# A change to a kernel

A Trainium2 kernel in Tile. Each change is traced through the code before it is run; then its result is given, and at the end why.

## The kernel

This version passes the check below. Lines that stand in the diff are not repeated here, as marked.

~~~python
# ... lines 1 to 3 stand in the diff
import concourse.tile as tile
from concourse import mybir
from concourse.masks import make_identity
from concourse._compat import with_exitstack
F32 = mybir.dt.float32
F16 = mybir.dt.float16
F8 = mybir.dt.float8e5
AF = mybir.ActivationFunctionType
ALU = mybir.AluOpType
PSUM = bass.MemoryType.PSUM
DRAM = bass.MemoryType.DRAM
C = 96
HD = 576
S = 56
NT = S * S
HA = 192
HF = 384
R = 14
NS = S // R
W = R * S
NK = 4
NB2 = W // 2
SK = 2 * S
EPS = 1e-5
TAPS = [(0, 0)] + [(a, b) for a in (-1, 0, 1) for b in (-1, 0, 1) if (a, b) != (0, 0)]
def dft_constants():
    n = np.arange(S, dtype=np.float64)
    def quad(c, s):
        return np.stack([np.stack([c, s], 1), np.stack([-s, c], 1)], 0)
    a = 2 * np.pi * np.outer(n, n) / S
    wa = quad(np.cos(a), -np.sin(a)).transpose(0, 1, 3, 2).reshape(SK, SK)
    wc = quad(np.cos(a), np.sin(a)).transpose(0, 1, 3, 2).reshape(SK, SK)
    wb = np.zeros((SK + 2, S, SK))
    wd = np.zeros((SK, S, S))
    for j in range(S):
        b = 2 * np.pi * np.outer(n, j + S * n) / NT
        wb[:SK, j] = quad(np.cos(b), -np.sin(b)).reshape(SK, SK) / S
        wd[:S, j] = np.cos(b) / S
        wd[S:, j] = -np.sin(b) / S
    wb[SK, :, :S] = 1.0
    wb[SK + 1, :, S:] = 1.0
    return {
        "wa": wa.astype(np.float32),
        "wb": wb.reshape(SK + 2, S * SK).astype(np.float32),
        "wc": wc.astype(np.float32),
        "wd": wd.reshape(SK, S * S).astype(np.float32),
    }
@with_exitstack
def tile_kernel(ctx: ExitStack, tc: tile.TileContext, d: dict, out: bass.AP):
    nc = tc.nc
    x = d["x"]
    nimg = x.shape[0]
    const = ctx.enter_context(tc.tile_pool(name="const", bufs=1))
    ps2 = ctx.enter_context(tc.tile_pool(name="ps2", bufs=3, space=PSUM))
    pso = ctx.enter_context(tc.tile_pool(name="pso", bufs=1, space=PSUM))
    dram = ctx.enter_context(tc.tile_pool(name="scratch", bufs=2, space=DRAM))
    def psum():
        return ps2.tile([128, 2, 512], F32, name="ps", tag="ps")
    def cst(shape, name, dt=F32):
        return const.tile(shape, dt, name=name, tag=name)
    def rsqrt(o, v, tmp):
        nc.vector.reciprocal(tmp, v)
        nc.scalar.activation(o, tmp, AF.Sqrt)
        nc.vector.tensor_mul(tmp, o, o)
        nc.vector.tensor_mul(tmp, tmp, v)
        nc.vector.tensor_scalar(tmp, tmp, -0.5, 1.5, ALU.mult, ALU.add)
        nc.vector.tensor_mul(o, o, tmp)
    ident = cst([128, 128], "ident")
    make_identity(nc, ident)
    mean_w = cst([C, C], "mean_w")
    nc.vector.memset(mean_w, 1.0 / C)
    w1T = cst([C, HD], "w1T")
    nc.sync.dma_start(out=w1T, in_=d["w1T"])
    w2T = cst([128, NK + 1, C], "w2T")
    nc.sync.dma_start(
        out=w2T[:, 0:NK, :], in_=d["w2T"][0 : NK * 128, :].rearrange("(k p) c -> p k c", p=128)
    )
    for o in (0, 64):
        nc.sync.dma_start(out=w2T[o : o + 64, NK, :], in_=d["w2T"][NK * 128 :, :])
    wdw = cst([128, NK + 1, 9], "wdw")
    nc.sync.dma_start(out=wdw, in_=d["wdw"])
    watt = cst([C + 1, HA], "watt")
    nc.sync.dma_start(out=watt[0:C, :], in_=d["a_w1T"])
    w2a = cst([C, 2, C], "w2a")
    nc.sync.dma_start(out=w2a, in_=d["a_w2T"].rearrange("(k p) c -> p k c", p=C))
    ri = cst([SK, HA], "ri")
    nc.sync.dma_start(out=ri[0:S, :], in_=d["rd"].partition_broadcast(S))
    nc.sync.dma_start(out=ri[S:SK, :], in_=d["id"].partition_broadcast(S))
    wa = cst([SK, SK], "wa")
    nc.sync.dma_start(out=wa, in_=d["wa"])
    wc = cst([SK, SK], "wc")
    nc.sync.dma_start(out=wc, in_=d["wc"])
    wb = cst([SK + 2, S, SK], "wb")
    nc.sync.dma_start(out=wb.rearrange("p k m -> p (k m)"), in_=d["wb"])
    wd = cst([SK, S, S], "wd")
    nc.sync.dma_start(out=wd.rearrange("p k m -> p (k m)"), in_=d["wd"])
    sb1 = cst([128, 2, NK + 1], "sb1")
    sbd = cst([128, 2, NK + 1], "sbd")
    b2c = cst([C, 1], "b2c")
    b2a = cst([C, 1], "b2a")
    w1q = cst([C, HF], "w1q", F8)
    w2q = cst([128, 3, C], "w2q", F8)
    b1q = cst([128, 3], "b1q")
    b2q = cst([C, 1], "b2q")
    diag = cst([128, 9, 128], "diag")
    with tc.tile_pool(name="setup", bufs=1) as sp:
        def row(name, n, p):
            t = sp.tile([p, n], F32, name=f"row_{name}")
            nc.sync.dma_start(out=t, in_=d[name].partition_broadcast(p))
            return t
        def scale_of(g, v, shape, name):
            s = sp.tile(shape, F32, name=f"s_{name}")
            tmp = sp.tile(shape, F32, name=f"t_{name}")
            nc.vector.tensor_scalar_add(v, v, EPS)
            rsqrt(s, v, tmp)
            nc.vector.tensor_mul(s, s, g)
            return s
        def shift_of(o, b, m, s, shape, name):
            tmp = sp.tile(shape, F32, name=f"h_{name}")
            nc.vector.tensor_mul(tmp, m, s)
            nc.vector.tensor_sub(o, b, tmp)
        vec = sp.tile([128, 8, NK + 1], F32, name="vec")
        nc.sync.dma_start(out=vec, in_=d["bn"])
        for at, sb, nm in ((0, sb1, "1"), (4, sbd, "d")):
            shape = [128, NK + 1]
            s = scale_of(vec[:, at, :], vec[:, at + 3, :], shape, nm)
            nc.vector.tensor_copy(sb[:, 0, :], s)
            shift_of(sb[:, 1, :], vec[:, at + 1, :], vec[:, at + 2, :], s, shape, nm)
        col = sp.tile([C, 9], F32, name="col")
        nc.sync.dma_start(out=col, in_=d["cols"])
        for at, b, nm in ((0, b2c, "c"), (4, b2a, "a")):
            s = scale_of(col[:, at : at + 1], col[:, at + 3 : at + 4], [C, 1], f"col{nm}")
            shift_of(b, col[:, at + 1 : at + 2], col[:, at + 2 : at + 3], s, [C, 1], f"col{nm}")
        s = scale_of(row("g2", C, 128), row("v2", C, 128), [128, C], "w2")
        nc.vector.tensor_mul(w2T, w2T, s.unsqueeze(1).to_broadcast([128, NK + 1, C]))
        s = scale_of(row("a_g2", C, C), row("a_v2", C, C), [C, C], "w2a")
        nc.vector.tensor_mul(w2a, w2a, s.unsqueeze(1).to_broadcast([C, 2, C]))
        s = scale_of(row("a_g1", HA, C + 1), row("a_v1", HA, C + 1), [C + 1, HA], "watt")
        nc.vector.tensor_mul(watt[0:C, :], watt[0:C, :], s[0:C, :])
        sh = sp.tile([C + 1, HA], F32, name="sh")
        shift_of(sh, row("a_b1", HA, C + 1), row("a_m1", HA, C + 1), s, [C + 1, HA], "watt")
        nc.vector.tensor_copy(watt[C : C + 1, :], sh[C : C + 1, :])
        for t, (dr, dc) in enumerate(TAPS):
            k = 3 * (dr + 1) + dc + 1
            nc.vector.tensor_scalar_mul(diag[:, t, :], ident, wdw[:, NK, k : k + 1])
        f1 = sp.tile([C, HF], F32, name="f1")
        nc.sync.dma_start(out=f1, in_=d["f_W1T"])
        nc.vector.tensor_copy(w1q, f1, saturate=False)
        f2 = sp.tile([128, 3, C], F32, name="f2")
        nc.sync.dma_start(out=f2, in_=d["f_W2T"].rearrange("(k p) c -> p k c", p=128))
        nc.vector.tensor_copy(w2q, f2, saturate=False)
        fb = sp.tile([128, 3], F32, name="fb")
        nc.sync.dma_start(out=fb, in_=d["f_b1"])
        fb8 = sp.tile([128, 3], F8, name="fb8")
        nc.vector.tensor_copy(fb8, fb, saturate=False)
        nc.vector.tensor_copy(b1q, fb8)
        fc8 = sp.tile([C, 1], F8, name="fc8")
        nc.vector.tensor_copy(fc8, col[:, 8:9], saturate=False)
        nc.vector.tensor_copy(b2q, fc8)
    lnx_ring = [cst([C + 1, R, 2, S], f"lnx{j}") for j in range(2)]
    for t in lnx_ring:
        nc.gpsimd.memset(t[C : C + 1, :, :, :], 1.0)
    yb_ring = [cst([SK + 2, 4, HA], f"yb{j}") for j in range(3)]
    for t in yb_ring:
        nc.sync.dma_start(
            out=t[SK : SK + 2, :, :], in_=d["bias"].unsqueeze(1).to_broadcast([2, 4, HA])
        )
# ... lines 171 to 183 stand in the diff
        else:
            nc.vector.tensor_copy(o, i)
    def layer_norm(write, t, width, blk, tag):
        nb = (width + 511) // 512
        per = width // nb
        n = width // blk
        ps = psum()
        for j in range(nb):
            nc.tensor.matmul(
                ps[0:C, j, 0:per], lhsT=mean_w, rhs=t[:, j * per : (j + 1) * per], start=True, stop=True
            )
        cen = w2.tile([C, width], F32, name=f"cen{tag}")
        cv = cen.rearrange("p (j w) -> p j w", j=nb)
# ... lines 197 to 206 stand in the diff
                stop=True,
            )
# ... lines 209 to 216 stand in the diff
                ps[0:C, k // nj, (k % nj) * blk : (k % nj + 1) * blk],
                lhsT=r[:, k : k + 1].to_broadcast([blk, C]),
                rhs=ident[0:blk, 0:blk],
                start=True,
# ... lines 221 to 502 stand in the diff
    def hidden(v):
        v = np.asarray(v)
        return np.concatenate([v, v[NK * 128 :]], 0).reshape((NK + 1, 128) + v.shape[1:]).swapaxes(0, 1)
    p, a, f = "L0_conv_", "L1_attn_", "L1_ffn_"
    bn = [hidden(i[p + n]) for n in ("g1", "b1", "m1", "v1", "gdw", "bdw", "mdw", "vdw")]
    cols = [i[p + n] for n in ("g2", "b2", "m2", "v2")]
    cols += [i[a + n] for n in ("bn2_gamma", "bn2_beta", "bn2_mean", "bn2_var")] + [i[f + "b2"]]
    wdw = np.asarray(i[p + "wdw"])[:, 0].swapaxes(1, 2).reshape(HD, 9)
    given = {
        "x": np.asarray(i["x"]).swapaxes(2, 3),
        "w1T": np.asarray(i[p + "w1"]).T,
        "w2T": np.asarray(i[p + "w2"]).T,
        "wdw": hidden(wdw),
        "bn": np.stack(bn, 1),
        "cols": np.stack([np.asarray(c) for c in cols], 1),
        "g2": i[p + "g2"],
        "v2": i[p + "v2"],
        "a_w1T": np.asarray(i[a + "w1"]).T,
        "a_w2T": np.asarray(i[a + "w2"]).T,
        "a_g1": i[a + "bn1_gamma"],
        "a_b1": i[a + "bn1_beta"],
        "a_m1": i[a + "bn1_mean"],
        "a_v1": i[a + "bn1_var"],
        "a_g2": i[a + "bn2_gamma"],
        "a_v2": i[a + "bn2_var"],
        "rd": np.diagonal(np.asarray(i[a + "r"])),
        "id": np.diagonal(np.asarray(i[a + "i"])),
        "bias": np.stack([np.asarray(i[a + "rb"]), np.asarray(i[a + "ib"])]),
        "f_W1T": np.asarray(i[f + "W1"]).T,
        "f_W2T": np.asarray(i[f + "W2"]).T,
        "f_b1": np.asarray(i[f + "b1"]).reshape(3, 128).T,
    }
    return {k: f32(v) for k, v in {**given, **dft_constants()}.items()}
def kernel(**inputs):
    import concourse.bacc as bacc
    from concourse.bass_utils import run_bass_kernel_spmd
    nc = bacc.Bacc("TRN2", target_bir_lowering=False, num_devices=1)
    given = layouts(inputs)
    arrays = {f"in_{k}_dram": v for k, v in given.items()}
    aps = {
        k: nc.dram_tensor(f"in_{k}_dram", v.shape, mybir.dt.from_np(v.dtype), kind="ExternalInput").ap()
        for k, v in given.items()
    }
    nimg = given["x"].shape[0]
    out = nc.dram_tensor("out_0_dram", (nimg, C, NT), F32, kind="ExternalOutput").ap()
    with tile.TileContext(nc) as tc:
        tile_kernel(tc, aps, out)
    r = run_bass_kernel_spmd(nc, [arrays], core_ids=[0])
    got = np.asarray(r.results[0]["out_0_dram"])
    return np.ascontiguousarray(got.reshape(nimg, C, S, S).swapaxes(2, 3))
~~~

## The check

Each version is built for the chip and then run in the instruction-level simulator with its race detector on. The run must end, and the outputs must be finite and agree with the reference within bounds. A version can fail by a data race, a semaphore race, a deadlock, NaN or inf, wrong values, a read of memory that it has not written, or a refusal by the build. The simulator fills memory that was never written with NaN and refuses most reads of bytes that still belong to an earlier tile. Tile gives a tile its slot at its first write; tiles of one tag take their slots in the order in which the code first writes them, while other ready work may be reordered; a deadlock over slots is found when the kernel is built.

## Change 1, to the kernel above

~~~diff
--- before.py
+++ after.py
@@ -1,3 +1,4 @@
+import itertools
 from contextlib import ExitStack
 import numpy as np
 import concourse.bass as bass
@@ -171,13 +172,9 @@
     w3 = ctx.enter_context(tc.tile_pool(name="w3", bufs=3))
     w2 = ctx.enter_context(tc.tile_pool(name="w2", bufs=2))
     w1 = ctx.enter_context(tc.tile_pool(name="w1", bufs=1))
-    count = {"lnx": 0, "yb": 0, "turn": 0}
-    def ring(tiles, key):
-        count[key] += 1
-        return tiles[count[key] % len(tiles)]
+    turns = itertools.count()
     def evacuate(o, i, relu=False):
-        count["turn"] += 1
-        if count["turn"] % 2:
+        if next(turns) % 2 == 0:
             nc.scalar.activation(o, i, AF.Relu if relu else AF.Copy)
         elif relu:
             nc.vector.tensor_relu(o, i)
@@ -197,10 +194,11 @@
         nc.vector.tensor_sub(cv, t.rearrange("p (j w) -> p j w", j=nb), ps[0:C, 0:nb, 0:per])
         sq = w1.tile([C, width], F32, name=f"sq{tag}")
         nc.scalar.activation(sq, cen, AF.Square)
-        var = ps[0:blk, 0, 496 : 496 + n]
+        yield
+        ps = psum()
         for k in range(n):
             nc.tensor.matmul(
-                ps[0:blk, 0, 496 + k : 497 + k],
+                ps[0:blk, 0, k : k + 1],
                 lhsT=sq[:, k * blk : (k + 1) * blk],
                 rhs=mean_w[:, 0:1],
                 start=True,
@@ -209,8 +207,10 @@
         v = w2.tile([blk, n], F32, name=f"v{tag}")
         r = w2.tile([blk, n], F32, name=f"r{tag}")
         tmp = w2.tile([blk, n], F32, name=f"tmp{tag}")
-        nc.vector.tensor_scalar_add(v, var, EPS)
+        nc.vector.tensor_scalar_add(v, ps[0:blk, 0, 0:n], EPS)
         rsqrt(r, v, tmp)
+        yield
+        ps = psum()
         nj = n // nb
         for k in range(n):
             nc.tensor.matmul(
@@ -221,282 +221,320 @@
                 stop=True,
             )
         write(cv, ps[0:C, 0:nb, 0:per])
+    tok, ydr, gdr, conved, projected, inverted = {}, {}, {}, set(), {}, {}
     base = [0, R - 1, 2 * R - 1, S - R - 2]
-    def conv_mix(img, t, ydr):
-        for u in range(NS // 2):
-            xs = []
-            for s in (2 * u, 2 * u + 1):
-                xt = w2.tile([C, R + 2, S], F32, name="xs")
-                nc.sync.dma_start(out=xt, in_=x[img, :, base[s] : base[s] + R + 2, :])
-                xs.append(xt)
-            ps = psum()
-            hs = w2.tile([128, R + 2, S], F32, name="hs")
-            for h in range(2):
-                s, o = 2 * u + h, 64 * h
-                for j in range(2):
-                    nc.tensor.matmul(
-                        ps[o : o + 64, j, 0:448],
-                        lhsT=w1T[:, NK * 128 :],
-                        rhs=xs[h][:, 8 * j : 8 * j + 8, :],
-                        start=True,
-                        stop=True,
-                    )
-                off = base[s] - (R * s - 1)
-                for j in range(2):
-                    lo, hi = max(8 * j + off, 0), min(8 * j + off + 8, R + 2)
-                    a, b = lo - off - 8 * j, hi - off - 8 * j
-                    nc.scalar.activation(
-                        hs[o : o + 64, lo:hi, :],
-                        ps[o : o + 64, j, a * S : b * S].rearrange("p (r c) -> p r c", c=S),
-                        AF.Relu,
-                        bias=sb1[o : o + 64, 1, NK : NK + 1],
-                        scale=sb1[o : o + 64, 0, NK : NK + 1],
-                    )
-                if off:
-                    z = 0 if off > 0 else R + 1
-                    nc.gpsimd.memset(hs[o : o + 64, z : z + 1, :], 0.0)
-            yield
-            ps = psum()
-            for j in range(2):
-                pv = ps[:, j, 0:NB2].rearrange("p (r c) -> p r c", c=S)
-                for n, (dr, dc) in enumerate(TAPS):
-                    ca, cb = max(0, -dc), S - max(0, dc)
-                    q = 7 * j + 1 + dr
-                    nc.tensor.matmul(
-                        pv[:, :, ca:cb],
-                        lhsT=diag[:, n, :],
-                        rhs=hs[:, q : q + 7, ca + dc : cb + dc],
-                        start=(n == 0),
-                        stop=(n == 8),
-                    )
-            ac = w1.tile([128, W], F32, name="ac")
-            nc.scalar.activation(
-                ac.rearrange("p (j w) -> p j w", j=2),
-                ps[:, :, 0:NB2],
-                AF.Relu,
-                bias=sbd[:, 1, NK : NK + 1],
-                scale=sbd[:, 0, NK : NK + 1],
-            )
-            yield
-            for h in range(2):
-                s = 2 * u + h
-                po = pso.tile([128, 2, 512], F32, name="po")
-                for j in range(2):
-                    nc.tensor.matmul(
-                        po[0:C, j, 0:NB2],
-                        lhsT=w2T[64 * h : 64 * h + 64, NK, :],
-                        rhs=ac[64 * h : 64 * h + 64, NB2 * j : NB2 * (j + 1)],
-                        start=True,
-                        stop=False,
-                    )
-                o = R * s - base[s]
-                for k in range(NK):
-                    ps = psum()
-                    for j in range(2):
-                        nc.tensor.matmul(
-                            ps[:, j, 0:448],
-                            lhsT=w1T[:, 128 * k : 128 * (k + 1)],
-                            rhs=xs[h][:, 8 * j : 8 * j + 8, :],
-                            start=True,
-                            stop=True,
-                        )
-                    hs = w2.tile([128, R + 2, S], F32, name="hs")
-                    nc.scalar.activation(
-                        hs.rearrange("p (j r) c -> p j (r c)", j=2),
-                        ps[:, :, 0:448],
-                        AF.Relu,
-                        bias=sb1[:, 1, k : k + 1],
-                        scale=sb1[:, 0, k : k + 1],
-                    )
-                    acc = w3.tile([128, R, S], F32, name="acc")
-                    for dr, dc in TAPS:
-                        tap = 3 * (dr + 1) + dc + 1
-                        w = wdw[:, k, tap : tap + 1]
-                        ra, rb = max(0, -(o + dr)), min(R, R + 2 - o - dr)
-                        ca, cb = max(0, -dc), S - max(0, dc)
-                        src = hs[:, ra + o + dr : rb + o + dr, ca + dc : cb + dc]
-                        dst = acc[:, ra:rb, ca:cb]
-                        if (dr, dc) == (0, 0):
-                            nc.vector.tensor_scalar_mul(dst, src, w)
-                        else:
-                            nc.vector.scalar_tensor_tensor(dst, src, w, dst, ALU.mult, ALU.add)
-                    a2 = acc.rearrange("p r c -> p (r c)")
-                    nc.scalar.activation(
-                        a2, a2, AF.Relu, bias=sbd[:, 1, k : k + 1], scale=sbd[:, 0, k : k + 1]
-                    )
-                    for j in range(2):
-                        nc.tensor.matmul(
-                            po[0:C, j, 0:NB2],
-                            lhsT=w2T[:, k, :],
-                            rhs=a2[:, NB2 * j : NB2 * (j + 1)],
-                            start=False,
-                            stop=(k == NK - 1),
-                        )
-                    yield
-                ts = t[:, W * s : W * (s + 1)]
-                nc.vector.scalar_tensor_tensor(
-                    ts.rearrange("p (j w) -> p j w", j=2),
-                    po[0:C, :, 0:NB2],
-                    b2c,
-                    xs[h][:, o : o + R, :].rearrange("p (j r) c -> p j (r c)", j=2),
-                    ALU.add,
-                    ALU.add,
-                )
-                lnx = ring(lnx_ring, "lnx")
-                def doubled(cen, fac):
-                    for j in range(2):
-                        sides = [
-                            i[:, j, :].rearrange("p (r c) -> p r c", c=S).unsqueeze(2).to_broadcast([C, R // 2, 2, S])
-                            for i in (cen, fac)
-                        ]
-                        nc.vector.tensor_mul(lnx[0:C, j * R // 2 : (j + 1) * R // 2, :, :], *sides)
-                layer_norm(doubled, ts, W, 98, "a")
-                yield
-                for g0 in range(0, R, 4):
-                    g = min(4, R - g0)
-                    ps = psum()
-                    pv = ps.rearrange("p j (q w) -> p (j q) w", w=256)
-                    for q in range(g):
-                        nc.tensor.matmul(
-                            pv[0:SK, q, 0:HA],
-                            lhsT=lnx[:, g0 + q, :, :].rearrange("p a c -> p (a c)"),
-                            rhs=watt,
-                            start=True,
-                            stop=True,
-                        )
-                    z = w2.tile([SK, 4, HA], F32, name="z")
-                    nc.vector.scalar_tensor_tensor(
-                        z[:, 0:g, :],
-                        pv[0:SK, 0:g, 0:HA],
-                        0.0,
-                        ri.unsqueeze(1).to_broadcast([SK, g, HA]),
-                        ALU.max,
-                        ALU.mult,
-                    )
-                    ps = psum()
-                    for j in range(g // 2):
-                        nc.tensor.matmul(
-                            ps[0:SK, j, 0 : 2 * HA],
-                            lhsT=wa,
-                            rhs=z[:, 2 * j : 2 * j + 2, :],
-                            start=True,
-                            stop=True,
-                        )
-                    ya = w2.tile([SK, 4 * HA], F32, name="ya")
-                    nc.scalar.activation(
-                        ya[:, 0 : g * HA].rearrange("p (j w) -> p j w", w=2 * HA),
-                        ps[0:SK, 0 : g // 2, 0 : 2 * HA],
-                        AF.Copy,
-                    )
-                    n2 = R * s + g0
-                    nc.sync.dma_start(
-                        out=ydr[:, n2 * HA : (n2 + g) * HA], in_=ya[:, 0 : g * HA]
-                    )
-                    yield
-    def spectrum(ydr, gdr):
-        yv = ydr.rearrange("(k r) (n h) -> k (r n) h", r=2, h=HA)
-        for kg in range(S // 4):
-            yb = ring(yb_ring, "yb")
-            nc.sync.dma_start(
-                out=yb[0:SK, :, :], in_=yv[4 * kg : 4 * kg + 4].rearrange("k p h -> p k h")
-            )
-            ps = psum()
-            pv = ps.rearrange("p j (q w) -> p (j q) w", w=256)
-            for q in range(4):
-                nc.tensor.matmul(
-                    pv[0:SK, q, 0:HA], lhsT=wb[:, 4 * kg + q, :], rhs=yb[:, q, :], start=True, stop=True
-                )
-            v = w2.tile([SK, 4, HA], F32, name="v")
-            evacuate(v, pv[0:SK, :, 0:HA], relu=True)
-            ps = psum()
+    xs, ac, po = {}, {}, {}
+    def load_strip(img, s):
+        xs[img, s] = w3.tile([C, R + 2, S], F32, name="xs")
+        nc.sync.dma_start(out=xs[img, s], in_=x[img, :, base[s] : base[s] + R + 2, :])
+    def last_channels(img, u):
+        hs = w2.tile([128, R + 2, S], F32, name="hs")
+        ps = psum()
+        for h in range(2):
+            s, o = 2 * u + h, 64 * h
+            if (img, s) not in xs:
+                load_strip(img, s)
             for j in range(2):
                 nc.tensor.matmul(
-                    ps[0:SK, j, 0 : 2 * HA], lhsT=wc, rhs=v[:, 2 * j : 2 * j + 2, :], start=True, stop=True
+                    ps[o : o + 64, j, 0:448],
+                    lhsT=w1T[:, NK * 128 :],
+                    rhs=xs[img, s][:, 8 * j : 8 * j + 8, :],
+                    start=True,
+                    stop=True,
                 )
-            gc = w2.tile([SK, 4 * HA], F32, name="gc")
-            evacuate(gc.rearrange("p (j w) -> p j w", j=2), ps[0:SK, :, 0 : 2 * HA])
-            nc.sync.dma_start(out=gdr[:, 4 * kg * HA : 4 * (kg + 1) * HA], in_=gc)
-            yield
-    def mix_ffn(img, t, gdr):
-        NW = 8 * S
-        gv = gdr.rearrange("(n r) (k h) -> n (r k) h", r=2, h=HA)
-        for ng in range(S // 8):
-            ps = psum()
-            for half in range(2):
-                n0 = 8 * ng + 4 * half
-                gd = w3.tile([SK, 4, HA], F32, name="gd")
-                nc.sync.dma_start(out=gd, in_=gv[n0 : n0 + 4].rearrange("n p h -> p n h"))
-                for q in range(4):
-                    for c in range(2):
-                        at = (4 * half + q) * S
-                        nc.tensor.matmul(
-                            ps[0:C, c, at : at + S],
-                            lhsT=gd[:, q, C * c : C * (c + 1)],
-                            rhs=wd[:, n0 + q, :],
-                            start=True,
-                            stop=True,
-                        )
-            y = w2.tile([C, 2, NW], F32, name="y")
-            evacuate(y, ps[0:C, :, 0:NW])
-            ps = psum()
+            off = base[s] - (R * s - 1)
+            for j in range(2):
+                lo, hi = max(8 * j + off, 0), min(8 * j + off + 8, R + 2)
+                a, b = lo - off - 8 * j, hi - off - 8 * j
+                nc.scalar.activation(
+                    hs[o : o + 64, lo:hi, :],
+                    ps[o : o + 64, j, a * S : b * S].rearrange("p (r c) -> p r c", c=S),
+                    AF.Relu,
+                    bias=sb1[o : o + 64, 1, NK : NK + 1],
+                    scale=sb1[o : o + 64, 0, NK : NK + 1],
+                )
+            if off:
+                z = 0 if off > 0 else R + 1
+                nc.gpsimd.memset(hs[o : o + 64, z : z + 1, :], 0.0)
+        yield
+        ps = psum()
+        for j in range(2):
+            pv = ps[:, j, 0:NB2].rearrange("p (r c) -> p r c", c=S)
+            for n, (dr, dc) in enumerate(TAPS):
+                ca, cb = max(0, -dc), S - max(0, dc)
+                q = 7 * j + 1 + dr
+                nc.tensor.matmul(
+                    pv[:, :, ca:cb],
+                    lhsT=diag[:, n, :],
+                    rhs=hs[:, q : q + 7, ca + dc : cb + dc],
+                    start=(n == 0),
+                    stop=(n == 8),
+                )
+        ac[img, u] = w2.tile([128, W], F32, name="ac")
+        nc.scalar.activation(
+            ac[img, u].rearrange("p (j w) -> p j w", j=2),
+            ps[:, :, 0:NB2],
+            AF.Relu,
+            bias=sbd[:, 1, NK : NK + 1],
+            scale=sbd[:, 0, NK : NK + 1],
+        )
+    def channels(img, s, k, ahead):
+        u, h = divmod(s, 2)
+        xt = xs[img, s]
+        if ahead:
+            load_strip(*ahead)
+        ps = psum()
+        for j in range(2):
+            nc.tensor.matmul(
+                ps[:, j, 0:448],
+                lhsT=w1T[:, 128 * k : 128 * (k + 1)],
+                rhs=xt[:, 8 * j : 8 * j + 8, :],
+                start=True,
+                stop=True,
+            )
+        hs = w2.tile([128, R + 2, S], F32, name="hs")
+        nc.scalar.activation(
+            hs.rearrange("p (j r) c -> p j (r c)", j=2),
+            ps[:, :, 0:448],
+            AF.Relu,
+            bias=sb1[:, 1, k : k + 1],
+            scale=sb1[:, 0, k : k + 1],
+        )
+        yield
+        o = R * s - base[s]
+        acc = w3.tile([128, R, S], F32, name="acc")
+        for dr, dc in TAPS:
+            tap = 3 * (dr + 1) + dc + 1
+            w = wdw[:, k, tap : tap + 1]
+            ra, rb = max(0, -(o + dr)), min(R, R + 2 - o - dr)
+            ca, cb = max(0, -dc), S - max(0, dc)
+            src = hs[:, ra + o + dr : rb + o + dr, ca + dc : cb + dc]
+            dst = acc[:, ra:rb, ca:cb]
+            if (dr, dc) == (0, 0):
+                nc.scalar.activation(dst, src, AF.Copy, scale=w)
+            else:
+                nc.vector.scalar_tensor_tensor(dst, src, w, dst, ALU.mult, ALU.add)
+        yield
+        a2 = acc.rearrange("p r c -> p (r c)")
+        nc.scalar.activation(a2, a2, AF.Relu, bias=sbd[:, 1, k : k + 1], scale=sbd[:, 0, k : k + 1])
+        yield
+        if k == 0:
+            po[img, s] = pso.tile([128, 2, 512], F32, name="po")
+            for j in range(2):
+                nc.tensor.matmul(
+                    po[img, s][0:C, j, 0:NB2],
+                    lhsT=w2T[64 * h : 64 * h + 64, NK, :],
+                    rhs=ac[img, u][64 * h : 64 * h + 64, NB2 * j : NB2 * (j + 1)],
+                    start=True,
+                    stop=False,
+                )
+        for j in range(2):
+            nc.tensor.matmul(
+                po[img, s][0:C, j, 0:NB2],
+                lhsT=w2T[:, k, :],
+                rhs=a2[:, NB2 * j : NB2 * (j + 1)],
+                start=False,
+                stop=(k == NK - 1),
+            )
+        if k == NK - 1:
+            tok[img, s] = w3.tile([C, W], F32, name="t", bufs=10)
+            nc.vector.scalar_tensor_tensor(
+                tok[img, s].rearrange("p (j w) -> p j w", j=2),
+                po.pop((img, s))[0:C, :, 0:NB2],
+                b2c,
+                xt[:, o : o + R, :].rearrange("p (j r) c -> p j (r c)", j=2),
+                ALU.add,
+                ALU.add,
+            )
+            del xs[img, s]
+            conved.add((img, s))
+    def conv_jobs(img):
+        for u in range(NS // 2):
+            yield True, last_channels(img, u)
+            for s in (2 * u, 2 * u + 1):
+                for k in range(NK):
+                    at = (img, s + 2) if s + 2 < NS else (img + 1, s + 2 - NS)
+                    ahead = at if k == NK - 1 and at[0] < nimg and at not in xs else None
+                    yield True, channels(img, s, k, ahead)
+    lnx_of = {}
+    def norm_strip(img, s):
+        lnx = lnx_of[img, s] = lnx_ring[s % 2]
+        def doubled(cen, fac):
+            for j in range(2):
+                sides = [
+                    i[:, j, :].rearrange("p (r c) -> p r c", c=S).unsqueeze(2).to_broadcast([C, R // 2, 2, S])
+                    for i in (cen, fac)
+                ]
+                nc.vector.tensor_mul(lnx[0:C, j * R // 2 : (j + 1) * R // 2, :, :], *sides)
+        yield from layer_norm(doubled, tok[img, s], W, 98, "a")
+    def project(img, s, g0):
+        if img not in ydr:
+            ydr[img] = dram.tile([SK, S * HA], F32, name="ydr")
+        lnx = lnx_of[img, s]
+        g = min(4, R - g0)
+        ps = psum()
+        pv = ps.rearrange("p j (q w) -> p (j q) w", w=256)
+        for q in range(g):
+            nc.tensor.matmul(
+                pv[0:SK, q, 0:HA],
+                lhsT=lnx[:, g0 + q, :, :].rearrange("p a c -> p (a c)"),
+                rhs=watt,
+                start=True,
+                stop=True,
+            )
+        z = w2.tile([SK, 4, HA], F32, name="z")
+        nc.vector.scalar_tensor_tensor(
+            z[:, 0:g, :],
+            pv[0:SK, 0:g, 0:HA],
+            0.0,
+            ri.unsqueeze(1).to_broadcast([SK, g, HA]),
+            ALU.max,
+            ALU.mult,
+        )
+        yield
+        ps = psum()
+        for j in range(g // 2):
+            nc.tensor.matmul(
+                ps[0:SK, j, 0 : 2 * HA], lhsT=wa, rhs=z[:, 2 * j : 2 * j + 2, :], start=True, stop=True
+            )
+        ya = w2.tile([SK, 4 * HA], F32, name="ya")
+        nc.scalar.activation(
+            ya[:, 0 : g * HA].rearrange("p (j w) -> p j w", w=2 * HA),
+            ps[0:SK, 0 : g // 2, 0 : 2 * HA],
+            AF.Copy,
+        )
+        n2 = R * s + g0
+        nc.sync.dma_start(out=ydr[img][:, n2 * HA : (n2 + g) * HA], in_=ya[:, 0 : g * HA])
+        projected[img] = projected.get(img, 0) + g
+    def project_jobs():
+        strips = [(i, s) for i in range(nimg) for s in range(NS)]
+        for at, after in zip(strips, strips[1:] + [None]):
+            if at == strips[0]:
+                yield lambda at=at: at in conved, norm_strip(*at)
+            if after:
+                yield lambda after=after: after in conved, norm_strip(*after)
+            else:
+                yield True, iter(())
+            for g0 in range(0, R, 4):
+                yield True, project(*at, g0)
+    yb_turn = itertools.count()
+    def spectrum(img, kg):
+        if img not in gdr:
+            gdr[img] = dram.tile([SK, S * HA], F32, name="gdr")
+        yv = ydr[img].rearrange("(k r) (n h) -> k (r n) h", r=2, h=HA)
+        yb = yb_ring[next(yb_turn) % len(yb_ring)]
+        nc.sync.dma_start(out=yb[0:SK, :, :], in_=yv[4 * kg : 4 * kg + 4].rearrange("k p h -> p k h"))
+        yield
+        ps = psum()
+        pv = ps.rearrange("p j (q w) -> p (j q) w", w=256)
+        for q in range(4):
+            nc.tensor.matmul(
+                pv[0:SK, q, 0:HA], lhsT=wb[:, 4 * kg + q, :], rhs=yb[:, q, :], start=True, stop=True
+            )
+        v = w2.tile([SK, 4, HA], F32, name="v")
+        evacuate(v, pv[0:SK, :, 0:HA], relu=True)
+        yield
+        ps = psum()
+        for j in range(2):
+            nc.tensor.matmul(
+                ps[0:SK, j, 0 : 2 * HA], lhsT=wc, rhs=v[:, 2 * j : 2 * j + 2, :], start=True, stop=True
+            )
+        gc = w2.tile([SK, 4 * HA], F32, name="gc")
+        evacuate(gc.rearrange("p (j w) -> p j w", j=2), ps[0:SK, :, 0 : 2 * HA])
+        nc.sync.dma_start(out=gdr[img][:, 4 * kg * HA : 4 * (kg + 1) * HA], in_=gc)
+        inverted[img] = inverted.get(img, 0) + 4
+    def spectrum_jobs(img):
+        for kg in range(S // 4):
+            yield lambda: projected.get(img) == S, spectrum(img, kg)
+    NG = R // 2
+    NW = NG * S
+    def mix_ffn(img, ng):
+        gv = gdr[img].rearrange("(n r) (k h) -> n (r k) h", r=2, h=HA)
+        gd = w2.tile([SK, NG, HA], F32, name="gd")
+        nc.sync.dma_start(out=gd, in_=gv[NG * ng : NG * (ng + 1)].rearrange("n p h -> p n h"))
+        yield
+        ps = psum()
+        for q in range(NG):
             for c in range(2):
                 nc.tensor.matmul(
-                    ps[0:C, 0, 0:NW], lhsT=w2a[:, c, :], rhs=y[:, c, :], start=(c == 0), stop=(c == 1)
+                    ps[0:C, c, q * S : (q + 1) * S],
+                    lhsT=gd[:, q, C * c : C * (c + 1)],
+                    rhs=wd[:, NG * ng + q, :],
+                    start=True,
+                    stop=True,
                 )
-            ts = t[:, NW * ng : NW * (ng + 1)]
-            nc.vector.scalar_tensor_tensor(ts, ps[0:C, 0, 0:NW], b2a, ts, ALU.add, ALU.add)
-            yield
-            u8 = w2.tile([C, NW], F8, name="u8")
-            uv = u8.unsqueeze(1)
-            layer_norm(lambda cen, fac: nc.vector.tensor_mul(uv, cen, fac, saturate=False), ts, NW, SK, "f")
-            yield
-            h16 = w2.tile([128, 3, NW], F16, name="h16")
-            h8 = w2.tile([128, 3, NW], F8, name="h8")
-            for c0, c1 in ((0, 2), (2, 3)):
-                ps = psum()
-                for c in range(c0, c1):
-                    nc.tensor.matmul(
-                        ps[:, c - c0, 0:NW], lhsT=w1q[:, 128 * c : 128 * (c + 1)], rhs=u8, start=True, stop=True
-                    )
-                nc.scalar.activation(h16[:, c0:c1, :], ps[:, 0 : c1 - c0, 0:NW], AF.Copy)
-            for c in range(3):
-                nc.vector.tensor_scalar(
-                    h16[:, c, :], h16[:, c, :], b1q[:, c : c + 1], 0.0, ALU.add, ALU.max
+        y = w2.tile([C, 2, NW], F32, name="y")
+        evacuate(y, ps[0:C, :, 0:NW])
+        yield
+        ps = psum()
+        for c in range(2):
+            nc.tensor.matmul(ps[0:C, 0, 0:NW], lhsT=w2a[:, c, :], rhs=y[:, c, :], start=(c == 0), stop=(c == 1))
+        ts = tok[img, ng // 2][:, NW * (ng % 2) : NW * (ng % 2 + 1)]
+        nc.vector.scalar_tensor_tensor(ts, ps[0:C, 0, 0:NW], b2a, ts, ALU.add, ALU.add)
+        yield
+        u8 = w2.tile([C, NW], F8, name="u8")
+        uv = u8.unsqueeze(1)
+        yield from layer_norm(
+            lambda cen, fac: nc.vector.tensor_mul(uv, cen, fac, saturate=False), ts, NW, 98, "f"
+        )
+        yield
+        h16 = w2.tile([128, 3, NW], F16, name="h16")
+        for c0, c1 in ((0, 2), (2, 3)):
+            ps = psum()
+            for c in range(c0, c1):
+                nc.tensor.matmul(
+                    ps[:, c - c0, 0:NW], lhsT=w1q[:, 128 * c : 128 * (c + 1)], rhs=u8, start=True, stop=True
                 )
-            nc.scalar.activation(h8, h16, AF.Copy, saturate=False)
-            ps = psum()
-            for c in range(3):
-                nc.tensor.matmul(
-                    ps[0:C, 0, 0:NW], lhsT=w2q[:, c, :], rhs=h8[:, c, :], start=(c == 0), stop=(c == 2)
-                )
-            y16 = w2.tile([C, NW], F16, name="y16")
-            nc.scalar.activation(y16, ps[0:C, 0, 0:NW], AF.Copy)
-            nc.vector.tensor_scalar_add(y16, y16, b2q)
-            nc.vector.tensor_add(ts, ts, y16)
-            nc.sync.dma_start(out=out[img, :, NW * ng : NW * (ng + 1)], in_=ts)
-            yield
-    steps = (NS // 2 * 2 + NS * (NK + 1 + (R + 3) // 4), S // 4, 3 * (S // 8))
-    live = {}
-    for i in range(nimg + 2):
-        run = []
-        if i < nimg:
-            live[i] = (
-                w3.tile([C, NT], F32, name="t"),
-                dram.tile([SK, S * HA], F32, name="ydr"),
-                dram.tile([SK, S * HA], F32, name="gdr"),
-            )
-            run.append([conv_mix(i, live[i][0], live[i][1]), 0, steps[0]])
-        if 0 <= i - 1 < nimg:
-            run.append([spectrum(*live[i - 1][1:]), 0, steps[1]])
-        if 0 <= i - 2:
-            run.append([mix_ffn(i - 2, live[i - 2][0], live[i - 2][2]), 0, steps[2]])
-        while run:
-            r = min(run, key=lambda e: e[1] / e[2])
-            r[1] += 1
-            try:
-                next(r[0])
-            except StopIteration:
-                run.remove(r)
+            nc.scalar.activation(h16[:, c0:c1, :], ps[:, 0 : c1 - c0, 0:NW], AF.Copy)
+        yield
+        h8 = w2.tile([128, 3, NW], F8, name="h8")
+        for c in range(3):
+            nc.vector.tensor_scalar(h16[:, c, :], h16[:, c, :], b1q[:, c : c + 1], 0.0, ALU.add, ALU.max)
+        nc.scalar.activation(h8, h16, AF.Copy, saturate=False)
+        yield
+        ps = psum()
+        for c in range(3):
+            nc.tensor.matmul(ps[0:C, 0, 0:NW], lhsT=w2q[:, c, :], rhs=h8[:, c, :], start=(c == 0), stop=(c == 2))
+        y16 = w2.tile([C, NW], F16, name="y16")
+        nc.scalar.activation(y16, ps[0:C, 0, 0:NW], AF.Copy)
+        nc.vector.tensor_scalar_add(y16, y16, b2q)
+        nc.vector.tensor_add(ts, ts, y16)
+        nc.sync.dma_start(out=out[img, :, NW * ng : NW * (ng + 1)], in_=ts)
+    def ffn_jobs(img):
+        for ng in range(S // NG):
+            yield lambda: inverted.get(img) == S, mix_ffn(img, ng)
+    def skewed(jobs):
+        active = []
+        def advance():
+            active[:] = [g for g in active if next(g, "end") != "end"]
+        for ready, job in jobs:
+            while ready is not True and not ready():
+                yield False
+            active.append(job)
+            advance()
+            yield True
+        while active:
+            advance()
+            yield True
+    def every(jobs):
+        return itertools.chain.from_iterable(jobs(i) for i in range(nimg))
+    streams = [
+        [skewed(every(conv_jobs)), (NK * NS + NS // 2), 0.0, 0],
+        [skewed(project_jobs()), NS * (1 + (R + 3) // 4), 0.3, 0],
+        [skewed(every(spectrum_jobs)), S // 4, 1.45, 0],
+        [skewed(every(ffn_jobs)), S // NG, 2.2, 0],
+    ]
+    while streams:
+        streams.sort(key=lambda e: e[2] + e[3] / e[1])
+        for e in list(streams):
+            went = next(e[0], None)
+            if went is None:
+                streams.remove(e)
+            elif went:
+                e[3] += 1
+            else:
+                continue
+            break
 def layouts(i):
     def f32(a):
         return np.ascontiguousarray(np.asarray(a))
~~~

### Trace

**Step 1: the hunks.**
- `itertools` is imported. `count`/`ring` go, and `evacuate` alternates on `turns`.
- `layer_norm` becomes a generator with two yields and takes a fresh `ps` for the variance and for the broadcast.
- Convolution becomes `last_channels` and `channels`. Tags: `xs` (w3, 3 slots), `ac` (w2, 2), `hs` (2), `acc` (3), `po` (1). The image tile `t` becomes a strip tile `tok` with `bufs=10`.
- The centre tap moves to ScalarE with `scale=w`.
- `norm_strip`, `project`, `spectrum` and `mix_ffn` become jobs. `gd` becomes [112,7,192] with 2 slots, and the FFN width becomes 392.
- `skewed` and `streams` set the code order by offsets 0, 0.3, 1.45 and 2.2.

**Step 2: PSUM across yields.** Is a `ps` tile held over a yield? In `layer_norm` the first `ps` is read by `tensor_sub` before the yield, the second by `tensor_scalar_add` before its yield, and the third by `write`. `channels`, `project`, `spectrum` and `mix_ffn` also evacuate before yielding. Banks: 3·2 + 2 = 8. Column writes in one bank with `start=True` clear bits, not data, by the Trainium skill's PSUM page, and nothing accumulates there, so the variance columns survive.

**Step 3: convolution slots.** `advance` runs the oldest job first. `hs` of channel k is read in its step 2, before job k+1 writes its own. `acc` lives steps 2 to 4: three slots suffice. `po` of strip s is read at k=3 step 4, and strip s+1 writes `po` in a later advance. `ac` is written when `channels(0,0)` starts and read in that job's step 4. For `xs`, strip 3 is loaded at s=1, k=3 step 1, and strip 0's residual read came three advances after its k=3 job, so earlier. The first tap covers the whole accumulator: s=0 has o=0, rb=min(14,16); s=3 has o=2, rb=min(14,14). ScalarE takes a [P,1] scale, so the new operand is legal.

**Step 4: rings and the norm.** `norm_strip(0)` is project job 0, norm 1 is job 1, `project(0,0)` is job 2. Advance 2 runs norm 0's step 3 before project's step 1, so `lnx` is written first. Norm s+1 writes its ring slot after the last project of s-1 has read it. In the FFN, `cenf` lives steps 4 to 6; job j reads in step 6 before j+2 writes in step 4, in the same advance. `sqf`, with one slot, is read in step 5 before the next job's step 4. `yb` is written in step 1 and read in step 2, with three buffers. Nothing breaks.

**Step 5: widths and space.** With width 392, nb=1, n=4 blocks of 98, and `uv` is [96,1,392], matching `cen`. `tok[img, ng // 2]` with halves of 392 covers 784. Space: constants about 73.4 kB, w3 = 10752+9408+31360 = 51520, w2 about 72.9 kB, w1 4704. That is about 202.5 kB against about 212,800 bytes: it fits.

**Step 6: when is each `tok` written?** Conv jobs per image: 18, with k=3 at indices 4, 8, 13, 17. The write is at advance index+3: 7, 11, 16, 20. Global strip 10 is image 2, s=2: index 36+13 = 49, write at advance 52, key 52/18 = 2.889.

**Step 7: when is strip 0 last used?** `mix_ffn` steps: gd, y, residual, norm 1, 2, 3, h16, h8, output: nine. Strip 0 is used by FFN jobs 0 and 1. Job 1 ends at advance 9, key 2.2 + 9/8 = 3.325. This is later than 2.889. Do ten buffers cover it? Strips 0 to 10 are eleven tiles, so strip 10 needs strip 0's slot.

**Step 8: the stalls push it later.** In `skewed`, `while ready is not True and not ready(): yield False` does not advance active jobs. The last projection of image 0 needs advance 21, whose job waits for `(1,1) in conved`, at 29/18 = 1.611. Spectrum job 13 finishes at advance 15, but advance 14 waits for `projected.get(1) == S`, near 2.611. FFN then catches up from 2.2. Its advance 8 waits for `inverted.get(1) == S`, later still. Strip 0 is therefore not released earlier than step 7 says.

**Step 9: can the scheduler reorder out of it?** Strip 10's write, the `scalar_tensor_tensor` into `tok`, waits for strip 0's release, which depends on all its accessors. Norm of strip 10 is project job 46, key 2.6, so it is issued as soon as strip 10 is in `conved`. Its first matmul writes a `ps` tile and reads `tok[2,2]`. FFN jobs 0 and 1 still have `ps` tiles to write after it in the code, such as the `w2q` product at advances 8 and 9. Tiles of tag `ps` are first written in code order, so those products wait for the norm's matmul. The norm waits for strip 10, strip 10 for strip 0, and strip 0 for those products. That closes a cycle which other ready work cannot break.

**Step 10: does it depend on the batch?** It needs `nimg >= 3`; with two images there are only 8 strips. `nimg` comes from `x.shape[0]` and is not printed. The earlier code kept three whole images in `t` and ran `nimg + 2` rounds, and this code allots ten strips, which only makes sense for three or more images.

**Step 11: DRAM scratch.** `ydr[2]` is first written at project advance 43, after the stall to 2.611. Spectrum reads of image 0 end at advance 13, about 2.38. `gdr[2]` is written at spectrum advance 30, after the FFN's loads of image 0 at advance 7. The scratch tiles hold.

**Step 12: weighing.** The local hand-offs hold, and no race or unwritten read appeared. The lifetime of `tok` exceeds ten strips, and the ordered `ps` tag turns that into a circular wait on every schedule with three images or more. The forecast is a deadlock found at build; the doubt is the unseen batch size.

Verdict before the run: it deadlocks (chance of passing: 35 in 100).

### Result

The version deadlocked.

~~~text
DeadlockException: Deadlock detected!
Tile xs_2722 (needed by I-2723, InstDMACopy from kernel.py::229) is waiting for a slot of tag 'xs' (without tag= or offset=, a tile's tag is its name) of pool 'w3' (bufs=3); all of that tag's slots are held by xs_1883, xs_2090, xs_2464.
Tile po_2706 (needed by I-2707, InstMatmult from kernel.py::324) is waiting for a slot of tag 'po' (without tag= or offset=, a tile's tag is its name) of pool 'pso' (bufs=1); all of that tag's slots are held by po_2448.
Tile gd_2931 (needed by I-2932, InstDMACopy from kernel.py::454) is waiting for a slot of tag 'gd' (without tag= or offset=, a tile's tag is its name) of pool 'w2' (bufs=2); all of that tag's slots are held by gd_2566, gd_2800.
Tile t_2602 (needed by I-2603, InstTensorScalarPtr from kernel.py::341) is waiting for a slot of tag 't' (without tag= or offset=, a tile's tag is its name) of pool 'w3' (bufs=10); all of that tag's slots are held by t_1067, t_1249, t_1510, t_1734, t_1970, t_2152, t_396, t_499, t_705, t_887.
If the tiles on a line above must be live at the same time, raise bufs= for their tag or give some of them another tag.
  line 586, in kernel: with tile.TileContext(nc) as tc:
~~~

## Trying a fix

Steps 7 to 9 found it: `t_2602` is strip 10, and the ten held `t` tiles are strips 0 to 9. The repair has to end strip 0's FFN jobs before conv advance 52: stalled streams must finish active jobs, and the FFN must start draining earlier.

~~~diff
--- before.py
+++ after.py
@@ -510,4 +510,5 @@
         for ready, job in jobs:
             while ready is not True and not ready():
+                advance()
                 yield False
             active.append(job)
@@ -523,5 +524,5 @@
         [skewed(project_jobs()), NS * (1 + (R + 3) // 4), 0.3, 0],
         [skewed(every(spectrum_jobs)), S // 4, 1.45, 0],
-        [skewed(every(ffn_jobs)), S // NG, 2.2, 0],
+        [skewed(every(ffn_jobs)), S // NG, 1.7, 0],
     ]
     while streams:
~~~

Spectrum advance 15, at key 2.521, now opens the FFN. Its eight jobs start by 2.575 and drain from 2.7, so strip 0 ends before strip 10 at 2.889; later images repeat this one key later. Space is unchanged, whereas fourteen slots would overrun it. Draining only finishes older jobs sooner, so the other tags keep their order. The risk is a value or race fault that the deadlock hid. Chance of passing: 82 in 100.

The patched version passed the check.

The run confirms that the build now orders every instruction and that the check passes; the patched version was not run on a chip. The patch cures the lifetime while keeping `bufs=10`. It gives up the overlap of a stalled stream's last steps with its next jobs. "stalled streams must finish active jobs" is too strong: empty jobs after each image in `ffn_jobs` could finish them too, but they would count as advances and move the later keys. "the other tags keep their order" holds within a stream but not for `ps`, which all four streams share: the patch changes the code order in which their `ps` tiles are first written. Neither hunk was tested alone.

## Why change 1 failed

The rule is that a slot frees only after all accessors of its tile, while tiles of one tag are first written in code order. With ten slots, the code order must therefore place a strip's last FFN access before the first write of the tenth strip after it, unless that access can be scheduled without waiting for that write. Step 9 gives the `ps` order as what prevents this here. Before the change, rounds ensured this: `while run:` ended conv, spectrum and FFN of a round before the next `t` was made, and three images had three slots.

On a chip. The build stops while the instructions are being ordered, so no program exists and nothing reaches a chip.

The trace in hindsight. The forecast was right. Steps 6 to 8 decided it: the eleventh strip, its key against that of the last FFN use, and the gate on FFN advance 8, all of which recount correctly. Step 5 is false in "w2 about 72.9 kB": its tags sum to about 74.4 kB, so the total is about 204 kB, which still fits. Step 3 names only the first reader of `ac`: the k=0 job of the pair's second strip reads the other half at advance 8, still before the next `ac` is written at advance 10. The message settles the doubt of step 10: ten `t` tiles held and an eleventh requested mean at least three images. Step 9's chain through `ps` stays likely, because the message names `xs`, `po`, `gd` and `t` but not `ps`. The patched version passed with the slots unchanged and only the order moved, which bears out the lifetime count.

To carry over. When a software pipeline is re-cut into per-strip tiles, count the tiles first written between one tile's first write and its last access, including advances withheld by another stream's readiness test, and compare with `bufs`. Where the count reaches `bufs`, check whether the last access can still be scheduled without waiting for the blocked write; if it cannot, and none of that tag's other slots can come free first, the build deadlocks.
